# A change to a kernel

A Trainium2 kernel in raw Bass. Each change is traced through the code before it is run; then its result is given, and at the end why.

## The inputs

The reference program's inputs, by name, type and shape:

~~~text
L0_attn_x: float32 [4, 1024, 1024]
L0_attn_Wq: float32 [1024, 1024]
L0_attn_Wk: float32 [256, 1024]
L0_attn_Wv: float32 [256, 1024]
L0_attn_Wo: float32 [1024, 1024]
L0_ffn_in_gamma: float32 [1024]
L0_ffn_in_beta: float32 [1024]
L0_ffn_agg_w: float32 [1024, 1024]
L0_ffn_agg_b: float32 [1024]
L0_ffn_pn_gamma: float32 [1024]
L0_ffn_pn_beta: float32 [1024]
L0_ffn_d1_w: float32 [1024, 4096]
L0_ffn_d1_b: float32 [4096]
L0_ffn_d2_w: float32 [4096, 1024]
L0_ffn_d2_b: float32 [1024]
L0_ffn_bc_w: float32 [1024, 1024]
L0_ffn_bc_b: float32 [1024]
L0_ffn_gate_w: float32 [1024, 1024]
L0_ffn_gate_b: float32 [1024]
L0_ffn_out_gamma: float32 [1024]
L0_ffn_out_beta: float32 [1024]
~~~

## The kernel

This version passes the check below. Parts that the changes do not touch are left out, as marked.

~~~python
from contextlib import ExitStack
import concourse.bass as bass
from concourse import mybir
F32 = mybir.dt.float32
F32R = mybir.dt.float32r
ACT = mybir.ActivationFunctionType
ALU = mybir.AluOpType
AX = mybir.AxisListType
P = 128
B, T, C = 4, 1024, 1024
HEADS, KV, HS = 16, 4, 64
WINDOW, SINK = 512, 4
HID = 4096
KB = C // P
TB = T // P
HB = HID // P
BANK = 512
WB = WINDOW // P
WIDE = (WB + 1) * P
NEG = -3.0e38
SCALE = HS ** -0.5
# ... lines 22 to 26 left out
GROUP = HEADS // KV
UNITS = KV * TB
PT_SLOTS = 8
# ... lines 30 to 37 left out
def blocks_of(qb):
    return min(qb + 1, WB + 1)
# ... lines 40 to 44 left out
def ln_statistics(dve, ln, n, src, rows, st, mv):
    for half in range(2):
        last = dve.bn_stats(st[0:rows, half, :], src[:, half * BANK:(half + 1) * BANK])
# ... lines 48 to 57 left out
def ln_apply(dve, ln, n, dst, src, mv, rstd, rows):
    dve.wait_ge(ln.rstd_done, n + 1)
    return dve.tensor_scalar(dst, src, mv[0:rows, 0:1], rstd[0:rows, 0:1], ALU.subtract, ALU.mult)
def prepare_weights(nc, WT, Wq, Wk, Wv):
    SLOTS = 4
    with ExitStack() as ctx:
        def sb(name, shape, dt):
            return ctx.enter_context(nc.sbuf_tensor(name, shape, dt))
        def sem(name):
            return ctx.enter_context(nc.semaphore(name))
        raw = [sb(f"w_raw{s}", [P, C], F32) for s in range(SLOTS)]
        split = [sb(f"w_split{s}", [P, 2, C], F32R) for s in range(SLOTS)]
        ident = sb("w_ident", [P, P], F32)
        turned = [ctx.enter_context(nc.psum_tensor(f"w_turned{s}", [P, C], F32)) for s in range(SLOTS)]
# ... lines 72 to 79 left out
        with nc.Block() as block:
            @block.sync
            def _(sp):
# ... lines 83 to 89 left out
            def _(pool):
                pool.memset(ident[:, :], 0.0).then_inc(zeroed, 1)
                pool.wait_ge(zeroed, 1)
                pool.affine_select(out=ident[:, :], in_=ident[:, :], compare_op=ALU.not_equal, fill=1.0,
                                   base=0, pattern=[[-1, P]], channel_multiplier=1).then_inc(ident_ready, 1)
            @block.tensor
            def _(pe):
                pe.wait_ge(ident_ready, 1)
                for t in range(O0):
# ... lines 99 to 102 left out
                    for c in range(KB):
                        last = pe.transpose(turned[s][:, bass.ts(c, P)], raw[s][:, bass.ts(c, P)], ident[:, :])
                    last.then_inc(transposed, 1)
            @block.scalar
            def _(act):
                for t in range(SLOTS):
                    act.dma_start(raw[t][:, :], source(t)).then_inc(raw_loaded[t], 16)
                for t in range(O0):
# ... lines 111 to 114 left out
                    act.activation(split[s][:, 0, :], turned[s][:, :], ACT.Copy).then_inc(hi_ready, 1)
# ... lines 116 to 118 left out
            def _(dve):
                for t in range(O0):
                    s = t % SLOTS
                    dve.wait_ge(hi_ready, t + 1)
                    dve.tensor_tensor(split[s][:, 1, :], turned[s][:, :], split[s][:, 0, :].bitcast(F32),
                                      ALU.subtract).then_inc(lo_ready, 1)
def unit_of(s):
    return s // TB, s % TB
def has_sink(qb):
    return qb > WB
def turns_of(qb):
    return blocks_of(qb) + has_sink(qb)
def turns_before(u):
    b, s = divmod(u, UNITS)
    whole = sum(turns_of(qb) for qb in range(TB))
    return (KV * b + s // TB) * whole + sum(turns_of(qb) for qb in range(s % TB))
def blocks_before(u):
# ... lines 136 to 141 stand in the diff
    while left >= blocks_of(u % TB):
        left -= blocks_of(u % TB)
        u += 1
    return u
def attend(nc, WT, Y, BC, x, in_gamma, in_beta, agg_w, agg_b, pn_gamma, pn_beta, d1_w, d1_b, d2_w, d2_b,
           bc_w, bc_b):
    with ExitStack() as ctx:
        def sb(name, shape, dt=F32):
            return ctx.enter_context(nc.sbuf_tensor(name, shape, dt))
        def ps(name, cols):
            return ctx.enter_context(nc.psum_tensor(name, [P, cols], F32))
# ... lines 153 to 158 stand in the diff
        k_hi = sb("k_hi", [P, KV, TB, P + SINK], F32R)
        k_lo = sb("k_lo", [P, KV, TB, P + SINK], F32R)
        v = sb("v", [P, TB, KV, HS])
        q = sb("q", [P, GROUP, T], F32R)
        q_hi, q_lo = q[:, 0:GROUP // 2, :], q[:, GROUP // 2:GROUP, :]
        kw = q[:, :, :].rearrange("p h t -> p (h t)").rearrange("p (m n) -> p m n", m=K_TILES)
        probs = sb("probs", [P, 2 * GROUP, WIDTH])
        probs_flat = probs[:, :, :].rearrange("p h n -> p (h n)")
        xn = [probs_flat[:, C * t:C * t + C] for t in range(2)]
        pt = sb("pt", [P, PT_SLOTS, GROUP, P])
        mask = sb("mask", [P, WIDTH])
        mask4 = sb("mask4", [P, WIDE])
        y = [sb(f"y{n}", [P, 2 * P]) for n in range(2)]
        neg_max, row_sum, inv_sum = (sb(n, [P, 2 * GROUP]) for n in ("neg_max", "row_sum", "inv_sum"))
        ident = sb("ident", [P, P])
        fold = sb("fold", [P, 2, B])
        st = [sb(f"st{s}", [P, 2, 6]) for s in range(2)]
        mv = [sb(f"mv{s}", [P, 2]) for s in range(2)]
        rstd = [sb(f"rstd{s}", [P, 2]) for s in range(2)]
        eps_x, eps_ffn, minus_half = sb("eps_x", [P, 1]), sb("eps_ffn", [P, 1]), sb("minus_half", [P, 1])
        fw = [sb(f"fw{s}", [P, 4 * BANK]) for s in range(2)]
        rows = sb("rows", [P, BANK])
        small_rows = sb("small_rows", [P, C + KV * HS])
# ... lines 182 to 190 stand in the diff
        h_pre = sb("h_pre", [P, HB, B])
        cols = sb("cols", [P, HB * B + COLS - B])
        cols_view = cols[:, 0:HB * B].rearrange("p (k b) -> p k b", b=B)
        s_ps = [ps(f"s_ps{n}", 2 * BANK) for n in range(2)]
        t_ps = [ps(f"t_ps{n}", BANK) for n in range(2)]
        o_ps, j_ps = ps("o_ps", BANK), ps("j_ps", BANK)
        f_ps = o_ps
# ... lines 198 to 202 left out
        kw_loaded = sem("kw_loaded")
        fw_loaded = [sem(f"fw_loaded{s}") for s in range(2)]
        y_stored = [sem(f"y_stored{n}") for n in range(2)]
        bc_stored = sem("bc_stored")
        filled, masks_ready, ident_ready, fold_ready = (sem("filled"), sem("masks_ready"), sem("ident_ready"),
                                                        sem("fold_ready"))
# ... lines 209 to 215 stand in the diff
        inv_ready, normed = sem("inv_ready"), sem("normed")
        turned, pt_ready, pv_done, y_ready = sem("turned"), sem("pt_ready"), sem("pv_done"), sem("y_ready")
        fw_used, rows_ready, f_turned = sem("fw_used"), sem("rows_ready"), sem("f_turned")
        summed = sem("summed")
        t_rows_ready, cols_ready = sem("t_rows_ready"), sem("cols_ready")
        hid_turned, hid_ready, gelu_done = sem("hid_turned"), sem("hid_ready"), sem("gelu_done")
# ... lines 222 to 242 left out
        for s in range(2 * TB + 2, UNITS):
            TILES_AT[s] = [s]
        HIDDEN_AT = {TB: 0, 2 * TB: 1}
        SUMS = 2 * TB + UNITS - 2 * TB - 1
# ... lines 247 to 250 left out
        def piece_at(s):
            half, part = divmod(s, 4)
            piece = 2 * half + 2 + part // 2
            return (piece, *FILL[part]) if piece < 4 * KV else None
# ... lines 255 to 257 left out
        def piece_bank(piece):
            return t_ps[1] if piece == 1 else j_ps
        Q_LNS, LNS = 2, TB + 1
        with nc.Block() as block:
            @block.sync
            def _(sp):
                def fw_load(n):
# ... lines 265 to 269 left out
                    dst = fw[n % 2][:, :].rearrange("p (two n) -> p two n", two=2) if two else fw[n % 2][:, :]
                    sp.dma_start(dst, fw_source(n)).then_inc(fw_loaded[n % 2], 16)
# ... lines 272 to 278 left out
                def store_y(b, s):
                    g, qb = unit_of(s)
                    u = UNITS * b + s
                    sp.wait_ge(y_ready, u + 1)
                    sp.dma_start(Y[TB * b + qb, :, 2 * g:2 * g + 2, :],
# ... lines 284 to 300 left out
                for b in range(B):
# ... lines 302 to 305 left out
                    for s in range(UNITS + 2):
                        if 1 <= s < UNITS + 1:
                            for _ in TILES_AT[s - 1]:
                                fw_load(n)
                                n += 1
                        if s % TB in (2, 4) and s < UNITS:
                            g, slot = s // TB, s % TB // 2 - 1
                            sp.wait_ge(q_full, 4 * KV * b + 4 * g + 2 + slot + 1)
                            if g + 1 < KV:
# ... lines 315 to 317 left out
                        if s == UNITS and b + 1 < B:
                            sp.wait_ge(scores_ready, GROUP * UNITS * (b + 1))
# ... lines 320 to 330 left out
                for n in range(2):
                    sp.wait_ge(y_stored[n], 16 * B * UNITS // 2)
            @block.gpsimd
            def _(pool):
                pool.memset(small_rows[:, :], 0.0).then_inc(rows_zeroed, 1)
                pool.memset(ident[:, :], 0.0)
# ... lines 337 to 342 left out
                pool.wait_ge(filled, 1)
                pool.affine_select(out=ident[:, :], in_=ident[:, :], compare_op=ALU.not_equal, fill=1.0,
                                   base=0, pattern=[[-1, P]], channel_multiplier=1).then_inc(ident_ready, 1)
                for m in (mask, mask4):
                    pool.affine_select(out=m[:, 0:P], in_=m[:, 0:P], compare_op=ALU.is_ge, fill=NEG,
                                       base=-1, pattern=[[1, P]], channel_multiplier=-1)
                    pool.affine_select(out=m[:, WB * P:WIDE], in_=m[:, WB * P:WIDE], compare_op=ALU.is_ge, fill=NEG,
# ... lines 350 to 355 stand in the diff
                    for t in range(TB):
                        if t >= 2:
                            pool.wait_ge(x_turned, TB * b + t - 1)
                        elif b:
                            pool.wait_ge(turned, turns_before(UNITS * b - 1))
                        pool.dma_start(xn[t % 2], x[b, bass.ts(t, P), :]).then_inc(x_loaded[t % 2], 16)
                        if t >= 1:
                            ln_rstd(pool, ln, Q_LNS + LNS * b + t - 1, mv[(t - 1) % 2], rstd[(t - 1) % 2], P, eps_x,
                                    minus_half)
                    ln_rstd(pool, ln, Q_LNS + LNS * b + TB - 1, mv[(TB - 1) % 2], rstd[(TB - 1) % 2], P, eps_x,
                            minus_half)
                    ln_rstd(pool, ln, Q_LNS + LNS * b + TB, mv[0], rstd[0], B, eps_ffn, minus_half)
                    pool.wait_ge(v_ready, TB * b + 1)
# ... lines 369 to 381 stand in the diff
                    act.wait_ge(fw_used, tiles)
                    act.activation(rows[:, :], f_ps[:, :], ACT.Copy).then_inc(rows_ready, 1)
                def x_high(b, t):
                    act.wait_ge(x_turned, TB * b + t + 1)
                    act.activation(x_hi[:, :, bass.ts(t, P)], s_ps[t % 2][:, :].rearrange("p (k n) -> p k n", n=P),
                                   ACT.Copy).then_inc(x_hi_ready, 1)
                def v_copy(b, t):
                    act.wait_ge(v_full, TB * b + t + 1)
                    act.activation(v[:, t, :, :], t_ps[0][:, 0:KV * HS].rearrange("p (g d) -> p g d", d=HS),
                                   ACT.Copy).then_inc(v_ready, 1)
                def k_copies(b, n):
                    m, ch = n % 2, n // 2
                    act.wait_ge(k_full, 4 * b + n + 1)
                    for head in range(2):
                        for half in range(2):
                            last = act.activation(k_hi[HS * half:HS * half + HS, 2 * m + head, 4 * ch:4 * ch + 4, 0:P],
                                                  (j_ps, t_ps[1])[m][HS * head:HS * head + HS, :]
                                                  .rearrange("p (k n) -> p k n", n=P), ACT.Copy)
                    last.then_inc(k_hi_ready, 1)
                def q_copies(b, piece):
                    pair, ch = piece % 2, piece // 2 % 2
                    act.wait_ge(q_full, 4 * KV * b + piece + 1)
                    act.activation(q_hi[:, pair, bass.ts(ch, BANK)], piece_bank(piece)[:, :], ACT.Copy
                                   ).then_inc(q_hi_ready, 1)
                def take_turned(b, s, i):
                    _, qb = unit_of(s)
# ... lines 408 to 423 stand in the diff
                    width = blocks_of(qb) * P + (SINK if has_sink(qb) else 0)
                    slot = GROUP * (u % 2) + head
                    act.wait_ge(masked, GROUP * u + head + 1)
                    act.activation(probs[:, slot, 0:width], probs[:, slot, 0:width], ACT.Exp,
# ... lines 428 to 434 stand in the diff
                    for i in range(6):
                        if i < n:
                            take_turned(b, s - 1, i)
                        if i in (1, 2, 4, 5) and s < UNITS:
                            exponentials(b, s, i - 1 - (i > 3))
                    if piece_end(s) is not None and s < UNITS:
                        q_copies(b, piece_end(s))
                for b in range(B):
# ... lines 443 to 448 left out
                            k_copies(b, 0)
                            k_copies(b, 1)
                            if b == 0:
                                copy_rows(AGG_TILES)
                    k_copies(b, 2)
                    k_copies(b, 3)
                    q_copies(b, 0)
# ... lines 456 to 462 stand in the diff
                copy_rows(FW_ALL)
            @block.tensor
            def _(pe):
                pe.wait_ge(ident_ready, 1)
                pe.wait_ge(fold_ready, 1)
                def turn_rows(n):
                    pe.wait_ge(t_rows_ready, n + 1)
                    for k in range(KB):
                        last = pe.matmul(f_cols[:, B * k:B * k + B], small_rows[0:64, bass.ts(k, P)],
                                         ident[0:64, COLS:COLS + B], start=True, stop=True)
                    last.then_inc(f_turned, 1)
                def ffn_tile(n, first, start, stop):
                    pe.wait_ge(fw_loaded[n % 2], 16 * (n // 2) + 16)
                    for j in range(4):
                        last = pe.matmul(f_ps[COLS * j:COLS * j + COLS, :], cols[:, B * first[j]:B * first[j] + COLS],
                                         fw[n % 2][:, bass.ts(j, BANK)], start=start, stop=stop)
# ... lines 479 to 481 left out
                def fold_rows(n):
                    pe.wait_ge(rows_ready, n + 1)
                    if 0 < n < 1 + 3 * B:
                        pe.wait_ge(y_ready, UNITS * (n // 3))
# ... lines 486 to 488 left out
                def turn(b, t):
# ... lines 490 to 492 left out
                    elif b:
                        pe.wait_ge(masked, GROUP * UNITS * b)
                    for c in range(KB):
                        last = pe.transpose(s_ps[t % 2][:, bass.ts(c, P)], xn[t % 2][:, bass.ts(c, P)], ident[:, :])
                    last.then_inc(x_turned, 1)
                def v_proj(b, t):
                    pe.wait_ge(x_lo_ready, TB * b + t + 1)
                    if t == 0:
                        pe.wait_ge(vw_loaded, 32 * b + 32)
                        if b:
                            pe.wait_ge(pt_ready, turns_before(UNITS * b))
                    else:
                        pe.wait_ge(v_ready, TB * b + t)
                    for c in range(KB):
                        for xs, wp in ((x_hi, 0), (x_hi, 1), (x_lo, 0)):
                            last = pe.matmul(t_ps[0][:, 0:KV * HS], xs[:, c, bass.ts(t, P)],
                                             w[:, :, wp * C + c * P:wp * C + c * P + P],
                                             start=(c == 0 and xs is x_hi and wp == 0), stop=(c == KB - 1 and xs is x_lo))
                    last.then_inc(v_full, 1)
                def proj(out, weights, ch, a, z):
                    for i in range(a, z):
                        c, m = divmod(i, 3)
                        wp, xs = ((0, x_hi), (0, x_lo), (1, x_hi))[m]
                        last = pe.matmul(out[:, :], weights[:, wp * C + c * P:wp * C + c * P + P],
                                         xs[:, c, bass.ts(ch, BANK)], start=i == 0, stop=i == STEPS - 1)
                    return last
                def k_proj(b, n):
                    m, ch = n % 2, n // 2
                    if n == 0:
                        pe.wait_ge(kw_loaded, 32 * b + 32)
                        if b:
                            pe.wait_ge(y_ready, UNITS * b)
# ... lines 525 to 528 left out
                    proj((j_ps, t_ps[1])[m], kw[:, m, :], ch, 0, STEPS).then_inc(k_full, 1)
                def q_proj(b, piece, a, z):
                    g, ch, pair = piece // 4, piece // 2 % 2, piece % 2
                    if a == 0:
                        if ch == 0:
                            pe.wait_ge(w_loaded[pair], 16 * (KV * b + g) + 16)
                        if piece < 2:
                            pe.wait_ge(k_lo_ready, 4 * b + 3 + piece)
                        else:
                            pe.wait_ge(q_lo_ready, 4 * KV * b + piece)
# ... lines 539 to 541 left out
                def scores(b, s, pair):
                    g, qb = unit_of(s)
                    u = UNITS * b + s
                    n = blocks_of(qb)
                    if s % 4 == 0:
                        pe.wait_ge(q_lo_ready, 4 * KV * b + 2 * (s // 4) + pair + 1)
                    if s == 0 and pair == 0:
                        pe.wait_ge(k_lo_ready, 4 * b + 4)
                    if s == WB + 1 and pair == 0:
                        pe.wait_ge(k_sink_ready, b + 1)
                    if s or pair:
                        pe.wait_ge(masked, GROUP * u + 2 * pair)
                    first = qb - n + 1
                    pieces = [(0, slice(first, first + min(n, WB)), P)]
                    if n > WB:
                        pieces.append((BANK, slice(qb, qb + 1), P + (SINK if has_sink(qb) else 0)))
                    for o, blocks, keys in pieces:
                        width = (blocks.stop - blocks.start) * keys
                        for m, (qs, k) in enumerate(((q_hi, k_hi), (q_hi, k_lo), (q_lo, k_hi))):
                            for head in range(2):
                                h = slice(HS * head, HS * head + HS)
                                last = pe.matmul(s_ps[head][:, o:o + width], qs[h, pair, bass.ts(qb, P)],
                                                 k[h, g, blocks, 0:keys], start=m == 0, stop=m == 2)
                    last.then_inc(scores_ready, 2)
                def turn_probs(b, s, i):
                    _, qb = unit_of(s)
                    u = UNITS * b + s
                    if i == 0:
                        pe.wait_ge(normed, GROUP * u + GROUP)
                    if turns_before(u) + i >= 2:
# ... lines 572 to 581 stand in the diff
                    u = UNITS * b + s
                    n = blocks_of(qb)
                    if s == 0:
                        pe.wait_ge(v_ready, TB * b + TB)
                    if u:
                        pe.wait_ge(y_ready, u)
                    pe.wait_ge(summed, sums_before(b, min(s + 2, UNITS)))
# ... lines 589 to 595 stand in the diff
                            lhs, rhs = v[:, qb - n + 1 + i, g, :], pt[:, (blocks_before(u) + i) % PT_SLOTS, :, :]
                        else:
                            lhs, rhs = v_sink[:, g, :], pt_sink[u % 2]
                        for half in range(2):
                            last = pe.matmul(o_ps[HS * half:HS * half + HS, 0:2 * P], lhs, rhs[:, half::2, :],
                                             start=i == 0, stop=i == turns_of(qb) - 1)
                    last.then_inc(pv_done, 1)
                def turn_hidden(b, s, half):
                    pe.wait_ge(rows_ready, 1 + 3 * b + half + 1)
                    pe.wait_ge(y_ready, UNITS * b + s - 1)
                    spread = ident[:, :].rearrange("p (j n) -> p j n", n=COLS)[:, :, 0:B]
                    for i in range(4):
                        last = pe.matmul(f_ps[:, 4 * B * i:4 * B * i + 4 * B], rows[:, bass.ts(i, P)], spread,
                                         start=True, stop=True)
                    last.then_inc(hid_turned, 1)
                def ffn_step(b, s):
                    if UNITS * b + s > 1:
                        pe.wait_ge(y_ready, UNITS * b + s - 1)
# ... lines 614 to 628 left out
                def step(b, s):
                    turns = turns_of(unit_of(s - 1)[1]) if s else 0
                    fill = piece_at(s)
                    a, z = fill[1:] if fill else (0, 0)
                    early = a > 0
                    for i in range(max(turns, GROUP)):
# ... lines 635 to 642 left out
                        if a < z and (early or i >= 2):
                            more = min(z, a + (3 if early else 2))
                            q_proj(b, fill[0], a, more)
                            a = more
                    if a < z:
                        q_proj(b, fill[0], a, z)
# ... lines 649 to 651 left out
                for b in range(B):
# ... lines 653 to 671 left out
                    for s in range(UNITS):
                        step(b, s)
                    for i in range(6):
                        turn_probs(b, UNITS - 1, i)
                        if i < 2 and b + 1 < B:
                            turn(b + 1, i)
                    values(b, UNITS - 1)
# ... lines 679 to 685 left out
            def _(dve):
                dve.wait_ge(ident_ready, 1)
                for ch in range(2):
                    last = dve.tensor_reduce(
                        fold[:, ch, :], ident[:, :].rearrange("p (k c n) -> p c n k", k=2, c=2)[:, ch, 0:B, :], AX.X, ALU.add)
                last.then_inc(fold_ready, 1)
                def scale_cols(gamma, n):
                    dve.wait_ge(f_turned, n + 1)
                    for k in range(KB):
                        last = dve.tensor_scalar(cols_view[:, k, :], f_cols[:, B * k:B * k + B],
                                                 affine[:, gamma, k:k + 1], affine[:, gamma + 1, k:k + 1],
                                                 ALU.mult, ALU.add)
                    last.then_inc(cols_ready, 1)
                def add_rows(n, dst, carry):
                    dve.wait_ge(folded, n + 1)
                    for ch in range(2):
                        part = bass.ts(ch, BANK)
                        out = dst[:, part] if carry is None else rows[COLS * ch:COLS * ch + B, :]
# ... lines 704 to 706 left out
                    if carry is not None:
                        last.then_inc(biased, 1)
                        dve.wait_ge(biased, n)
                        for ch in range(2):
                            part = bass.ts(ch, BANK)
                            dve.tensor_tensor(dst[:, part], carry[:, part], rows[COLS * ch:COLS * ch + B, :],
# ... lines 713 to 719 left out
                def x_low(b, t):
                    dve.wait_ge(x_hi_ready, TB * b + t + 1)
                    dve.tensor_tensor(x_lo[:, :, bass.ts(t, P)], s_ps[t % 2][:, :].rearrange("p (k n) -> p k n", n=P),
                                      x_hi[:, :, bass.ts(t, P)].bitcast(F32), ALU.subtract).then_inc(x_lo_ready, 1)
                def k_low(b, n):
                    m, ch = n % 2, n // 2
                    dve.wait_ge(k_hi_ready, 4 * b + n + 1)
                    for head in range(2):
                        h = slice(HS * head, HS * head + HS)
                        for half in range(2):
                            last = dve.tensor_tensor(
                                k_lo[HS * half:HS * half + HS, 2 * m + head, 4 * ch:4 * ch + 4, 0:P],
                                (j_ps, t_ps[1])[m][h, :].rearrange("p (k n) -> p k n", n=P),
                                k_hi[h, 2 * m + head, 4 * ch:4 * ch + 4, 0:P].bitcast(F32), ALU.subtract)
                    last.then_inc(k_lo_ready, 1)
                def q_low(b, piece):
                    pair, ch = piece % 2, piece // 2 % 2
                    dve.wait_ge(q_hi_ready, 4 * KV * b + piece + 1)
                    dve.tensor_tensor(q_lo[:, pair, bass.ts(ch, BANK)], piece_bank(piece)[:, :],
                                      q_hi[:, pair, bass.ts(ch, BANK)].bitcast(F32), ALU.subtract
                                      ).then_inc(q_lo_ready, 1)
                def mask_scores(b, s, head):
                    _, qb = unit_of(s)
                    u = UNITS * b + s
                    n = blocks_of(qb) * P
                    width = n + (SINK if has_sink(qb) else 0)
                    m = mask4[:, 0:n] if qb == WB else mask[:, WIDE - n:WIDE - n + width]
                    slot = GROUP * (u % 2) + head
                    if u == 0 and head == 0:
                        dve.wait_ge(masks_ready, 3)
                    dve.wait_ge(scores_ready, GROUP * u + head + 1)
                    dve.tensor_tensor_reduce(out=probs[:, slot, 0:width], in0=s_ps[head % 2][:, 0:width], in1=m,
                                             scale=-SCALE, scalar=-NEG, op0=ALU.add, op1=ALU.min,
                                             accum_out=neg_max[:, slot:slot + 1]).then_inc(masked, 1)
                def invert(b, s, pair):
                    u = UNITS * b + s
                    part = slice(GROUP * (u % 2) + 2 * pair, GROUP * (u % 2) + 2 * pair + 2)
                    dve.wait_ge(exp_done, GROUP * u + 2 * pair + 2)
                    dve.reciprocal(inv_sum[:, part], row_sum[:, part]).then_inc(inv_ready, 1)
                def divide(b, s, head):
                    _, qb = unit_of(s)
                    u = UNITS * b + s
                    width = blocks_of(qb) * P + (SINK if has_sink(qb) else 0)
                    slot = GROUP * (u % 2) + head
                    if head % 2 == 0:
                        dve.wait_ge(inv_ready, 2 * u + head // 2 + 1)
                    dve.tensor_scalar(probs[:, slot, 0:width], probs[:, slot, 0:width], inv_sum[:, slot:slot + 1], None,
                                      ALU.mult).then_inc(normed, 1)
                def take_y(b, s):
                    u = UNITS * b + s
                    dve.wait_ge(pv_done, u + 1)
# ... lines 771 to 776 stand in the diff
                    if b == 0 and half == 0:
                        dve.wait_ge(bias_spread, 1)
                    dve.tensor_tensor(h_pre[:, n:n + 16, :].rearrange("p (j i) r -> p j i r", i=4),
                                      f_ps[:, 0:16 * B].rearrange("p (i j r) -> p j i r", j=4, r=B),
                                      d1_bias_rows[:, n:n + 16, :].rearrange("p (j i) r -> p j i r", i=4),
                                      ALU.add).then_inc(hid_ready, 1)
                def add_sums(b, s):
# ... lines 784 to 801 left out
                def step(b, s):
# ... lines 803 to 806 left out
                    if s in HIDDEN_AT:
                        add_hidden(b, HIDDEN_AT[s])
                    invert(b, s, 0)
                    divide(b, s, 0)
                    divide(b, s, 1)
                    if TILES_AT[s]:
                        add_sums(b, s)
# ... lines 814 to 819 stand in the diff
                        q_low(b, piece_end(s))
                dve.wait_ge(last_loaded, 16)
                ln_statistics(dve, ln, 0, thought, B, st[0], mv[0])
                ln_apply(dve, ln, 0, thought, thought, mv[0], rstd[0], B).then_inc(last_normed, 1)
                dve.wait_ge(last_normed, 1)
                ln_statistics(dve, ln, 1, thought, B, st[1], mv[1])
                ln_apply(dve, ln, 1, t_rows, thought, mv[1], rstd[1], B).then_inc(t_rows_ready, 1)
# ... lines 827 to 833 left out
                for b in range(B):
# ... lines 835 to 855 left out
                    q_low(b, 0)
                    q_low(b, 1)
                    for s in range(UNITS):
                        step(b, s)
                    take_y(b, UNITS - 2)
                    if b + 1 < B:
                        stats(b + 1, 0)
# ... lines 863 to 868 stand in the diff
                    add_rows(1 + b, thought, thought)
                dve.wait_ge(thought_ready, 2 + 2 * B)
                dve.tensor_copy(t_rows, thought).then_inc(t_rows_ready, 1)
                dve.wait_ge(f_turned, 2 + B)
                dve.tensor_copy(cols_view[:, 0:KB, :], f_cols.rearrange("p (k b) -> p k b", b=B)).then_inc(cols_ready, 1)
                dve.wait_ge(bias_loaded, 48)
                add_rows(1 + B, t_rows, None)
def finish(nc, Wo, Y, BC, x, gate_w, gate_b, out_gamma, out_beta, out):
    TILES = B * TB
    with ExitStack() as ctx:
        def sb(name, shape, dt=F32):
            return ctx.enter_context(nc.sbuf_tensor(name, shape, dt))
        def ps(name):
            return ctx.enter_context(nc.psum_tensor(name, [P, C], F32))
        def sem(name):
            return ctx.enter_context(nc.semaphore(name))
        wo = sb("wo", [P, O_TILES, 2, KB, P], F32R)
        g_hi, g_lo = sb("g_hi", [P, KB, C], F32R), sb("g_lo", [P, KB, C], F32R)
        gate_bias, gamma, beta, bc = (sb(n, [P, C]) for n in ("gate_bias", "gamma", "beta", "bc"))
        xt = [sb(f"b_x{s}", [P, C]) for s in range(2)]
        xn = [sb(f"b_xn{s}", [P, C]) for s in range(2)]
        yt = [sb(f"b_y{s}", [P, C]) for s in range(2)]
        x_hi, x_lo = ([sb(f"{n}{s}", [P, KB, P], F32R) for s in range(2)] for n in ("bx_hi", "bx_lo"))
        y_hi, y_lo = sb("by_hi", [P, KB, P], F32R), sb("by_lo", [P, KB, P], F32R)
        a, res = sb("b_a", [P, C]), sb("b_res", [P, C])
        ident = sb("b_ident", [P, P])
# ... lines 895 to 900 left out
        RAW = len(raw)
# ... lines 902 to 911 left out
        xn_ready, turned = sem("b_xn_ready"), sem("b_turned")
# ... lines 913 to 915 left out
        normed, scaled, shifted, sig2_ready = sem("b_normed"), sem("b_scaled"), sem("b_shifted"), sem("b_sig2")
# ... lines 917 to 928 left out
        GROUP = TB // 2
        def tiles(eng, body, start=None):
            with eng.Fori(0, TILES // GROUP - 1) as i:
                if start:
                    start(i)
                for s in range(GROUP):
                    body(GROUP * i + s, s % 2, 2 * i + s // 2, i if s == 0 else None)
            if start:
                start(TILES // GROUP - 1)
            for s in range(GROUP):
                body(TILES - GROUP + s, s % 2, (TILES - GROUP + s) // 2, TILES // GROUP - 1 if s == 0 else None)
        def follows(t, n):
            return not isinstance(t, int) or t + n < TILES
        with nc.Block() as block:
            @block.sync
            def _(sp):
                start_counted(sp, stored, dma=True)
                for s in range(2):
                    sp.dma_start(xt[s][:, :], x_flat[bass.ts(s, P), :]).then_inc(x_loaded[s], 16)
                sp.dma_start(yt[0][:, :], y_rows[0:P, :]).then_inc(y_loaded[0], 16)
                for n in range(WEIGHTS):
                    if n >= RAW:
                        sp.wait_ge(w_lo_ready, n - RAW + 1)
                    src = (gate_w, Wo)[n % 2]
                    sp.dma_start(raw[n % RAW][:, :], src[bass.ts(n // 2, P), :]).then_inc(raw_loaded[n % RAW], 16)
                sp.wait_ge(w_lo_ready, WEIGHTS)
                sp.dma_start(yt[1][:, :], y_rows[bass.ts(1, P), :]).then_inc(y_loaded[1], 16)
                for dst, vec in ((gate_bias, gate_b), (gamma, out_gamma), (beta, out_beta)):
                    sp.dma_start(dst[:, :], vec.partition_broadcast(P)).then_inc(vec_loaded, 16)
                def load_bc(group):
                    if not isinstance(group, int) or group:
                        sp.wait_ge(mixed, after(GROUP * group))
                    sp.dma_start(bc[:, :], bc_rows[bass.ds(group, 1), :].rearrange("a c -> (a c)")
                                 .partition_broadcast(P)).then_inc(bc_loaded, 16)
                def body(t, s, pair, group):
                    if follows(t, 2):
                        sp.wait_ge(y_lo_ready, after(t + 1))
                        sp.dma_start(yt[s][:, :], y_rows[bass.ds(P * (t + 2), P), :]).then_inc(y_loaded[s], 16)
                    sp.wait_ge(res_ready, after(t + 1))
                    if follows(t, 2):
                        sp.dma_start(xt[s][:, :], x_flat[bass.ds(P * (t + 2), P), :]).then_inc(x_loaded[s], 16)
                    sp.dma_start(out_flat[bass.ts(t, P), :], res[:, :]).then_inc(stored, 16)
# ... lines 971 to 973 left out
            def _(pool):
                pool.memset(ident[:, :], 0.0)
# ... lines 976 to 979 left out
                pool.affine_select(out=ident[:, :], in_=ident[:, :], compare_op=ALU.not_equal, fill=1.0,
                                   base=0, pattern=[[-1, P]], channel_multiplier=1).then_inc(ident_ready, 1)
# ... lines 982 to 988 left out
            def _(act):
                for n in range(WEIGHTS):
                    if n % 2 == 0:
                        act.wait_ge(raw_loaded[n % RAW], 16 * (n // RAW) + 16)
                        act.activation(g_hi[:, n // 2, :], raw[n % RAW][:, :], ACT.Copy).then_inc(w_hi_ready, 1)
                    else:
                        act.wait_ge(wo_turned, n // 2 + 1)
                        act.activation(wo_flat(n // 2, 0), wo_ps(n // 2)[:, :], ACT.Copy).then_inc(w_hi_ready, 1)
                def hi_part(dst, src, ready):
                    act.activation(dst[:, :, :].rearrange("p k n -> p (k n)"), src[:, :], ACT.Copy).then_inc(ready, 1)
                act.wait_ge(turned, 1)
# ... lines 1000 to 1002 left out
                def body(t, s, pair, group):
                    act.wait_ge(z_ready, t + 1)
                    act.activation(a[:, :], a[:, :], ACT.Sigmoid).then_inc(sig_ready, 1)
                    if follows(t, 1):
                        act.wait_ge(turned, t + 2)
# ... lines 1008 to 1017 left out
            def _(pe):
                pe.wait_ge(ident_ready, 1)
                def turn(t, s):
                    pe.wait_ge(xn_ready, t + 1)
                    for c in range(KB):
                        last = pe.transpose(x_ps[:, bass.ts(c, P)], xn[s][:, bass.ts(c, P)], ident[:, :])
                    last.then_inc(turned, 1)
                def products(out_, hi, lo, w_hi, w_lo, blocks=range(KB)):
                    for c in blocks:
                        for lhs, rhs in ((hi, w_hi), (hi, w_lo), (lo, w_hi)):
                            for half in range(2):
                                last = pe.matmul(out_[:, bass.ts(half, BANK)], lhs[:, c, :], rhs(c, half),
# ... lines 1030 to 1032 left out
                def gate_part(part):
                    return lambda c, half: part[:, c, bass.ts(half, BANK)]
# ... lines 1035 to 1037 left out
                for n in range(O_TILES):
# ... lines 1039 to 1042 left out
                    for c in range(KB):
                        last = pe.transpose(wo_ps(n)[:, bass.ts(c, P)], raw[i % RAW][:, bass.ts(c, P)], ident[:, :])
# ... lines 1045 to 1058 left out
            def _(dve):
# ... lines 1060 to 1065 left out
                for n in range(WEIGHTS):
                    dve.wait_ge(w_hi_ready, n + 1)
                    if n % 2 == 0:
                        dst, src, hi = g_lo[:, n // 2, :], raw[n % RAW][:, :], g_hi[:, n // 2, :]
                    else:
                        dst, src, hi = wo_flat(n // 2, 1), wo_ps(n // 2)[:, :], wo_flat(n // 2, 0)
                    dve.tensor_tensor(dst, src, hi.bitcast(F32), ALU.subtract).then_inc(w_lo_ready, 1)
                def lo_part(dst, src, hi, hi_ready, n, ready):
                    dve.wait_ge(hi_ready, n)
                    dve.tensor_tensor(dst[:, :, :].rearrange("p k n -> p (k n)"), src[:, :],
# ... lines 1076 to 1080 left out
                def body(t, s, pair, group):
# ... lines 1082 to 1091 left out
                    dve.tensor_tensor(a[:, :], a[:, :], bc[:, :], ALU.mult).then_inc(mixed, 1)
# ... lines 1093 to 1100 left out
                    ln_apply(dve, ln, n, a[:, :], a[:, :], mv[s], rstd[s], P).then_inc(normed, 1)
                    dve.wait_ge(normed, t + 1)
                    dve.tensor_tensor(a[:, :], a[:, :], gamma[:, :], ALU.mult).then_inc(scaled, 1)
# ... lines 1104 to 1106 left out
                    dve.tensor_tensor(a[:, :], a[:, :], res[:, :], ALU.mult).then_inc(silu_done, 1)
                    dve.wait_ge(silu_done, t + 1)
                    dve.wait_ge(out_done, t + 1)
                    dve.tensor_tensor(a[:, :], out_ps[:, :], a[:, :], ALU.mult).then_inc(gated, 1)
# ... lines 1111 to 1115 left out
def program(nc, x, Wq, Wk, Wv, Wo, in_gamma, in_beta, agg_w, agg_b, pn_gamma, pn_beta, d1_w, d1_b, d2_w, d2_b,
            bc_w, bc_b, gate_w, gate_b, out_gamma, out_beta, out):
    WT = nc.dram_tensor("WT", (O0, P, 2 * C), F32, kind="Internal").ap()
    Y = nc.dram_tensor("Y", (B * TB, P, KB, P), F32, kind="Internal").ap()
    BC = nc.dram_tensor("BC", (B, 2, C), F32, kind="Internal").ap()
# ... lines 1121 to 1147 left out
~~~

## The check

Each version is built for the chip and then run in the instruction-level simulator with its race detector on. The run must end, and the outputs must be finite and agree with the reference within bounds. A version can fail by a data race, a semaphore race, a deadlock, NaN or inf, wrong values, a read of memory that it has not written, or a refusal by the build. The simulator fills memory that was never written with NaN and refuses most reads of bytes that still belong to an earlier tile. The race detector takes semaphore waits and drains, with what follows from them, as order. Queue order serves between TensorE's matmuls and transposes, except in the row-tile case below; on another engine it does not order a compute instruction's write after an earlier compute instruction's read, whatever the distance. It also counts as data races, when nothing orders them, two engines on one PSUM bank and 32-partition quadrant, reads included; two matmuls from different row tiles of one tiling mode into one bank and quadrant; and two Pool instructions in which different Q7 cores both read or both write the same 16 partitions, the cores being counted from each operand's start partition. A wait on an engine's compute instruction covers its earlier compute instructions. Most reads of SBUF or PSUM bytes last written under another tensor's name are refused, padding included.

## Change 1, to the kernel above

~~~diff
--- before.py
+++ after.py
@@ -136,6 +136,8 @@
     b, s = divmod(u, UNITS)
     whole = sum(blocks_of(qb) for qb in range(TB))
     return (KV * b + s // TB) * whole + sum(blocks_of(qb) for qb in range(s % TB))
+def packed_before(u):
+    return (TB - WB - 1) * (u // TB) + max(0, u % TB - WB - 1)
 def unit_with_block(m):
     whole = sum(blocks_of(qb) for qb in range(TB))
     u, left = TB * (m // whole), m % whole
@@ -153,6 +155,7 @@
         def sem(name):
             return ctx.enter_context(nc.semaphore(name))
         WIDTH = WIDE + SINK
+        SINKS = GROUP * SINK
         x_hi = sb("x_hi", [P, KB, T], F32R)
         x_lo = sb("x_lo", [P, KB, T], F32R)
         w = sb("w", [P, 2, 2 * C], F32R)
@@ -182,9 +185,11 @@
         thought = small_rows[0:B, 0:C]
         t_rows = small_rows[COLS:COLS + B, 0:C]
         bias_rows = small_rows[64:64 + B, 0:C]
-        pt_sink = [small_rows[96:96 + SINK, BANK * n:BANK * n + BANK].rearrange("p (h q) -> p h q", h=GROUP)
+        pt_sink = [small_rows[96:96 + SINKS, BANK * n:BANK * n + BANK].rearrange("p (h q) -> p h q", h=GROUP)
                    for n in range(2)]
-        v_sink = small_rows[96:96 + SINK, C:C + KV * HS].rearrange("p (g d) -> p g d", d=HS)
+        v_sink = small_rows[96:96 + SINKS, C:C + KV * HS].rearrange("p (g d) -> p g d", d=HS)
+        own_head = sb("own_head", [SINKS, GROUP])
+        sink_cols = [sb(f"sink_cols{n}", [P, GROUP, SINK]) for n in range(2)]
         affine = sb("affine", [P, 4, KB])
         d1_bias = sb("d1_bias", [P, HB])
         d1_bias_rows = sb("d1_bias_rows", [P, HB, B])
@@ -209,7 +214,8 @@
         ln = LayerNormStats(sem("ln_stats"), sem("ln_var"), sem("ln_rstd"), sem("ln_eps"), sem("ln_wait_over"))
         xn_ready, x_turned, x_hi_ready, x_lo_ready = sem("xn_ready"), sem("x_turned"), sem("x_hi_r"), sem("x_lo_r")
         k_full, k_hi_ready, k_lo_ready = sem("k_full"), sem("k_hi_r"), sem("k_lo_r")
-        k_sink_ready, v_sink_ready = sem("k_sink_r"), sem("v_sink_r")
+        k_sink_ready, v_sink_ready, own_ready = sem("k_sink_r"), sem("v_sink_r"), sem("own_ready")
+        sinks_packed = sem("sinks_packed")
         v_full, v_ready = sem("v_full"), sem("v_ready")
         q_full, q_hi_ready, q_lo_ready = sem("q_full"), sem("q_hi_r"), sem("q_lo_r")
         scores_ready, masked, exp_done = sem("scores_ready"), sem("masked"), sem("exp_done")
@@ -350,6 +356,14 @@
                                        base=0, pattern=[[-1, P]], channel_multiplier=1).then_inc(masks_ready, 1)
                 pool.wait_ge(masks_ready, 2)
                 pool.memset(mask4[:, 0:SINK], 0.0).then_inc(masks_ready, 1)
+                pool.memset(own_head[:, :], 1.0).then_inc(own_ready, 1)
+                pool.wait_ge(own_ready, 1)
+                pool.affine_select(out=own_head[:, :], in_=own_head[:, :], compare_op=ALU.is_ge, fill=0.0,
+                                   base=0, pattern=[[-SINK, GROUP]], channel_multiplier=1).then_inc(own_ready, 1)
+                pool.wait_ge(own_ready, 2)
+                pool.affine_select(out=own_head[:, :], in_=own_head[:, :], compare_op=ALU.is_ge, fill=0.0,
+                                   base=SINK - 1, pattern=[[SINK, GROUP]], channel_multiplier=-1
+                                   ).then_inc(own_ready, 1)
                 ln_rstd(pool, ln, 0, mv[0], rstd[0], B, eps_x, minus_half)
                 ln_rstd(pool, ln, 1, mv[1], rstd[1], B, eps_ffn, minus_half)
                 for b in range(B):
@@ -369,13 +383,24 @@
                     pool.wait_ge(ln.rstd_done, Q_LNS + LNS * b + TB + 1)
                     if b:
                         pool.wait_ge(k_sink_ready, b)
-                    pool.tensor_copy(v_sink, v[0:SINK, 0, :, :]).then_inc(v_sink_ready, 1)
-                    pool.wait_ge(v_sink_ready, b + 1)
+                    for head in range(GROUP):
+                        pool.dma_start(v_sink[SINK * head:SINK * head + SINK, :, :], v[0:SINK, 0, :, :]
+                                       ).then_inc(v_sink_ready, 16)
+                    pool.wait_ge(v_sink_ready, 16 * GROUP * (b + 1))
                     pool.wait_ge(k_lo_ready, 4 * b + 2)
                     for k in (k_hi, k_lo):
                         for block_no in range(WB + 1, TB):
                             last = pool.tensor_copy(k[:, :, block_no, P:P + SINK], k[:, :, 0, 0:SINK])
                     last.then_inc(k_sink_ready, 1)
+                    for s in range(UNITS):
+                        u = UNITS * b + s
+                        if has_sink(unit_of(s)[1]):
+                            slots = slice(GROUP * (u % 2), GROUP * (u % 2) + GROUP)
+                            pool.wait_ge(normed, GROUP * u + GROUP)
+                            if u >= 2:
+                                pool.wait_ge(turned, turns_before(u - 1))
+                            pool.tensor_copy(sink_cols[u % 2][:, :, :], probs[:, slots, WIDE:WIDE + SINK]
+                                             ).then_inc(sinks_packed, 1)
             @block.scalar
             def _(act):
                 def copy_rows(tiles):
@@ -408,16 +433,11 @@
                     u = UNITS * b + s
                     bank = t_ps[(turns_before(u) + i) % 2]
                     act.wait_ge(turned, turns_before(u) + i + 1)
-                    if i < blocks_of(qb):
-                        m = blocks_before(u) + i
-                        if m >= PT_SLOTS:
-                            act.wait_ge(pv_done, unit_with_block(m - PT_SLOTS) + 1)
-                        dst, src = pt[:, m % PT_SLOTS, :, :], bank[:, :]
-                    else:
-                        if u >= 2:
-                            act.wait_ge(pv_done, u - 1)
-                        dst, src = pt_sink[u % 2], bank[0:SINK, :]
-                    act.activation(dst, src.rearrange("p (h q) -> p h q", q=P), ACT.Copy).then_inc(pt_ready, 1)
+                    m = blocks_before(u) + i
+                    if m >= PT_SLOTS:
+                        act.wait_ge(pv_done, unit_with_block(m - PT_SLOTS) + 1)
+                    act.activation(pt[:, m % PT_SLOTS, :, :], bank[:, :].rearrange("p (h q) -> p h q", q=P), ACT.Copy
+                                   ).then_inc(pt_ready, 1)
                 def exponentials(b, s, head):
                     _, qb = unit_of(s)
                     u = UNITS * b + s
@@ -428,7 +448,7 @@
                                    bias=neg_max[:, slot:slot + 1], scale=-1.0,
                                    accum_out=row_sum[:, slot:slot + 1]).then_inc(exp_done, 1)
                 def step(b, s):
-                    n = turns_of(unit_of(s - 1)[1]) if s else 0
+                    n = blocks_of(unit_of(s - 1)[1]) if s else 0
                     if s == 2 * TB + 1:
                         act.wait_ge(hid_ready, 2 * b + 2)
                         act.activation(cols_view, h_pre[:, :, :], ACT.Gelu).then_inc(gelu_done, 1)
@@ -456,7 +476,7 @@
                     q_copies(b, 1)
                     for s in range(UNITS):
                         step(b, s)
-                    for i in range(6):
+                    for i in range(WB + 1):
                         take_turned(b, UNITS - 1, i)
                         if i < 2 and b + 1 < B:
                             x_high(b + 1, i)
@@ -572,10 +592,15 @@
                         pe.wait_ge(pt_ready, turns_before(u) + i - 1)
                     if s == 0 and i == 0:
                         pe.wait_ge(v_ready, TB * b + TB)
-                    rows_ = P if i < blocks_of(qb) else SINK
+                    if i == blocks_of(qb):
+                        pe.wait_ge(sinks_packed, packed_before(u) + 1)
+                        pe.transpose(t_ps[(turns_before(u) + i) % 2][0:SINKS, 0:P],
+                                     sink_cols[u % 2][:, :, :].rearrange("p h k -> p (h k)"), ident[:, :]
+                                     ).then_inc(turned, 1)
+                        return
                     for head in range(GROUP):
-                        last = pe.transpose(t_ps[(turns_before(u) + i) % 2][0:rows_, bass.ts(head, P)],
-                                            probs[:, GROUP * (u % 2) + head, P * i:P * i + rows_], ident[:, :])
+                        last = pe.transpose(t_ps[(turns_before(u) + i) % 2][:, bass.ts(head, P)],
+                                            probs[:, GROUP * (u % 2) + head, P * i:P * i + P], ident[:, :])
                     last.then_inc(turned, 1)
                 def values(b, s):
                     g, qb = unit_of(s)
@@ -589,7 +614,7 @@
                     if s + 1 in HIDDEN_AT:
                         pe.wait_ge(hid_ready, 2 * b + HIDDEN_AT[s + 1] + 1)
                     if s == WB + 1:
-                        pe.wait_ge(v_sink_ready, b + 1)
+                        pe.wait_ge(v_sink_ready, 16 * GROUP * (b + 1))
                     for i in range(turns_of(qb)):
                         pe.wait_ge(pt_ready, turns_before(u) + i + 1)
                         if i < n:
@@ -771,6 +796,19 @@
                     if u >= 2:
                         dve.wait_ge(y_stored[u % 2], 16 * (u // 2))
                     dve.tensor_copy(y[u % 2][:, :], o_ps[:, 0:2 * P]).then_inc(y_ready, 1)
+                def take_sinks(b, s):
+                    _, qb = unit_of(s)
+                    u = UNITS * b + s
+                    n = turns_before(u) + blocks_of(qb)
+                    if u == WB + 1:
+                        dve.wait_ge(own_ready, 3)
+                    dve.wait_ge(turned, n + 1)
+                    if u >= 2:
+                        dve.wait_ge(pv_done, u - 1)
+                    dve.tensor_tensor(pt_sink[u % 2],
+                                      t_ps[n % 2][0:SINKS, 0:P].unsqueeze(1).to_broadcast([SINKS, GROUP, P]),
+                                      own_head[:, :].unsqueeze(2).to_broadcast([SINKS, GROUP, P]),
+                                      ALU.mult).then_inc(pt_ready, 1)
                 def add_hidden(b, half):
                     n = 16 * half
                     dve.wait_ge(hid_turned, 2 * b + half + 1)
@@ -814,6 +852,8 @@
                     mask_scores(b, s, 2)
                     mask_scores(b, s, 3)
                     invert(b, s, 1)
+                    if s and has_sink(unit_of(s - 1)[1]):
+                        take_sinks(b, s - 1)
                     divide(b, s, 2)
                     divide(b, s, 3)
                     if piece_end(s) is not None:
@@ -863,6 +903,7 @@
                         normalise(b + 1, 0)
                         stats(b + 1, 1)
                         normalise(b + 1, 1)
+                    take_sinks(b, UNITS - 1)
                     take_y(b, UNITS - 1)
                     if b == 0:
                         dve.wait_ge(bias_loaded, 32)
~~~

### Trace

1. Hunks in order.
 - `packed_before` counts sink units before `u`.
 - `SINKS` = 16.
 - `pt_sink` and `v_sink` grow from 4 to 16 partitions (96..111 of `small_rows`). `own_head` [16,4] and two `sink_cols` [128,4,4] are new.
 - New semaphores `own_ready` and `sinks_packed`.
 - Pool builds `own_head`.
 - Pool fills `v_sink` with four DMAs on `v_sink_ready`, then packs probability columns into `sink_cols` per sink unit.
 - ScalarE `take_turned` loses its sink branch; its step count and tail become 5.
 - TensorE turns the sink with one transpose into `t_ps[...][0:16, 0:128]`. `values` waits for 64(b+1).
 - VectorE gains `take_sinks`, which writes `pt_sink` and increments `pt_ready`. It is called in `step` after `invert(b, s, 1)` and once in the tail.

2. `own_head`. The first select keeps p - 4h >= 0, the second keeps 3 + 4h - p >= 0, so head h owns rows 4h..4h+3. Both selects wait on the previous Pool result (`own_ready` 1, then 2). VectorE waits for 3 at u = 5, the first sink unit. Closed.

3. Operands of `take_sinks`. One input is PSUM partitions 0..15, one is SBUF partitions 0..15, and the output is SBUF partitions 96..111. Only one tensor input is in PSUM and only one is in SBUF, so the two-SBUF-input quadrant case does not arise. Row 4h+k of the transpose holds head h, sink key k; multiplied by `own_head` it stays only in head h's columns. Sixteen rows against `v_sink`, whose row 4h+k is value row k, give the right sum over k. The matmul has K = 16 at partition 96 on both operands. Legal and numerically right.

4. `v_sink` DMAs. Is the destination still being cleared? The `small_rows` memset is an earlier Pool instruction, and Pool later waits on `masks_ready` 2 and `own_ready` 2, which cover it. The source is v block 0, waited by `v_ready` 8b+1. Four DMAs add 64, and both waiters take the full 64(b+1). The old readers of `v_sink` are TensorE `values` of batch b-1. The new `v_ready` value follows from `v_full`, incremented by a later TensorE instruction, and that covers them. Closed.

5. `sink_cols`. The write for u waits for `normed` 4u+4. For u >= 2 it also waits for `turned` >= turns_before(u-1), which covers every turn through unit u-2, any earlier reader of that buffer included. Sink units per group are qb 5, 6, 7, so 3 = TB-WB-1. At u = 5 `packed_before` is 0 and TensorE waits for 1; at u = 7 it waits for 3; at u = 13 it is 3 and the wait is 4. The counts agree. Pool's read of `probs` precedes the sink transpose, and TensorE's later scores follow it in its queue, so the next `mask_scores` on those slots is ordered through `scores_ready`.

6. Does Pool now hold up the next batch into a deadlock? Its x loads for b+1 come after packing unit 31, which needs `normed` of unit 31. That comes from `divide` in VectorE step 31, before `stats(b + 1, 0)`. The packing also needs `turned` through unit 29. Neither depends on the next x. Load t = 0 writes slots 0..3, last used by unit 30, and `turned` >= turns_before(32b-1) covers that. No cycle appears in the printed lines.

7. `pt_ready` now has two incrementing engines. For a sink unit with base T = turns_before(u), ScalarE makes T+1..T+5 and VectorE is meant to make T+6. TensorE's sink turn has i = 5 and waits only for `pt_ready` >= T+4, so blocks 0..3 are copied and block 4 may not be. Can VectorE's increment arrive before ScalarE's fifth?

8. Inside `step`, for unit s-1: ScalarE step s runs `take_turned` i = 0..4, then at i = 5 `exponentials(b, s, 3)`. VectorE's `invert(b, s, 1)` waits `exp_done` >= 4u+4, with u the unit of s, so it waits on that exponential and covers the earlier `take_turned(b, s-1, 4)`. `take_sinks(b, s - 1)` comes after it, so the sixth increment follows the fifth. In the other direction, ScalarE's next increment needs `turned` of unit s, i = 0, which needs `normed` 4u+4 from `divide(b, s, 3)`, issued after `take_sinks`. Both directions are ordered. The suspicion closes for units 0..30 of each batch.

9. Tail, unit 31 (qb = 7, sink present). There is no step 32 in the batch, so no `exponentials` and no `invert` come between.
 - ScalarE: `for i in range(WB + 1): take_turned(b, UNITS - 1, i)`, with `x_high` only at i < 2.
 - TensorE: turns i = 0..5, with `turn(b + 1, i)` at i < 2, then `values(b, UNITS - 1)`.
 - VectorE: `take_y(b, UNITS - 2)`, the statistics and normalisation of x tiles 0 and 1 if b < 3, then `take_sinks(b, UNITS - 1)`.

10. Waits of that `take_sinks` at b = 0, u = 31. `turned` >= T+6 implies TensorE's turns through i = 5. Through `pt_ready` >= T+4 that reaches ScalarE copy 3, and it says nothing of copy 4. `pv_done` >= 30 reaches the values of unit 29. The work before it concerns `pv_done` 31 (values of unit 30) and x tiles 0 and 1, whose TensorE turns sit at i = 0 and 1. None of these follows ScalarE's copy of block 4. At b = 3 the x work is absent as well.

11. Consequence. With `pt_ready` at T+4, ScalarE copy 4 and VectorE's sink multiply are both enabled and unordered, and either may make T+5. `values` at i = 4 waits `pe.wait_ge(pt_ready, turns_before(u) + i + 1)`, which is T+5, then reads the `pt` slot that copy 4 writes. If VectorE is first, TensorE reads a slot still being written. Both increments can meet that one wait, whichever is faster in a given run. The old code had both increments on ScalarE in its own queue, so this was absent. The same ambiguity also leaves the `pt` slot read itself without an order.

12. PSUM banks. The sink turn uses bank (T+5)%2 while ScalarE's copy 4 reads (T+4)%2, so they never meet. The next turn on the sink's bank, T+7, waits for T+6, past `take_sinks`. `pt_sink` reuse is held by `pv_done` >= u-1. No conflict there.

13. Weighing. Operands, packing and values close. The fault is the shared counter at each batch's last unit, first met at b = 0, u = 31. It exists by construction of the waits, even where the timing gives right numbers, and the race detector judges order rather than luck. It should be met as a semaphore race on `pt_ready`; the related data race on `pt` is second, since it rests on the same ambiguous wait.

Verdict before the run: it fails with a semaphore race (chance of passing: 7 in 100).

### Result

The version failed with a semaphore race.

~~~text
SemaphoreRace: PE (I-7032) waits for semaphore $158 pt_ready >= 131, which can be met by Activation (I-2079) (incremented it to 131) and also by DVE (I-16494) (incremented it to 132): on hardware the wait may pass after either.
~~~

## Trying a fix

Steps 9 to 11 found it: turns_before(31) is 99 + 27 = 126, so PE's `pt_ready` >= 131 guards block 4 of unit 31. Activation's 131 and DVE's 132 are unordered in the tail. `take_sinks` must wait for ScalarE's fifth copy.

~~~diff
--- before.py
+++ after.py
@@ -804,4 +804,5 @@
                         dve.wait_ge(own_ready, 3)
                     dve.wait_ge(turned, n + 1)
+                    dve.wait_ge(pt_ready, n)
                     if u >= 2:
                         dve.wait_ge(pv_done, u - 1)
~~~

With n = T + 5, VectorE's increment follows all five ScalarE copies, so a wait for T+5 can count only those. Inside `step` the order already held. In the tail, ScalarE's copies need unit 30's values and x tiles 0 and 1, whose VectorE work stands before `take_sinks`, so no cycle appears. The remaining risk is a second fault at the next batch, in left-out lines or in the broadcast operands; it looks small. Chance of passing: 88 in 100.

The patched version passed the check.

The patched version passed with the order in place: VectorE's sixth increment now follows ScalarE's fifth in every sink unit. The check confirms the order; the version was not run on a chip. The patch cures the fault. It gives up only the freedom of the last unit's sink multiply to overlap the copy of block 4, since inside `step` the exponential's wait already implied the new one. A separate sink counter could keep that freedom.

## Why change 1 failed

The message reports a wait for 131 that either engine's increment can meet. The deciding rule is that an increment which a wait for at least a count did not count, and which can meet it in place of a counted one, races with it unless it is ordered after the wait or after the increments that the wait counted. VectorE's increment to 132 was ordered after neither. Before the change, ScalarE's queue gave that order. The Trainium skill's page "Trainium Architecture — The Big Picture" says that engines synchronise only through semaphores, so on a chip TensorE may read a `pt` slot still being written. Whether wrong values would show on a chip was not tried.

The trace in hindsight. The forecast before the first run was right, by the right cause. Steps 9 to 11 decided it.

Step 6 is false in "Load t = 0 writes slots 0..3". `xn[0]` is 1024 elements and a slot is 644, so it touches slots 0 and 1; the conclusion stands.

Step 4 rests on where `v_proj` is issued and step 5 on where the later scores are issued, both in left-out lines. The patched version meets no race there, which settles these doubts for the check only.

The second fault named, the read of the `pt` slot, does not show in the patched version: VectorE's increment can no longer stand in for the copy of block 4.

To carry over. When a change moves one of a counter's increments to another engine, check for each wait on that counter that every increment it does not count is ordered after the wait or after the increments it counts, and check the peeled last unit apart, where the steady loop's later waits are missing.
